# A change to a kernel

A Trainium2 kernel in raw Bass. Each change is traced through the code before it is run; then its result is given, and at the end why.

## The inputs

From the reference program:

~~~python
kernel_name = 'mk_xattn_ffn_d2_seqx_r8_b44a02'
~~~

The reference program's inputs, by name, type and shape:

~~~text
x: float32 [64, 64, 128]
ctx_1024: float32 [64, 64, 128]
mask_1x1xSxS2_ik0: int32 [1, 1, 64, 64]
mask_BxSxS2_ik1: int32 [64, 64, 64]
L0_xattn_w_q: float32 [128, 128]
L0_xattn_w_k: float32 [128, 128]
L0_xattn_w_v: float32 [128, 128]
L0_xattn_w_o: float32 [128, 128]
L0_ffn_w_router: float32 [8, 128]
L0_ffn_w1: float32 [128, 2048]
L0_ffn_w2: float32 [2048, 128]
L1_xattn_wq_kernel: float32 [128, 128]
L1_xattn_wq_bias: float32 [128]
L1_xattn_wk_kernel: float32 [128, 128]
L1_xattn_wk_bias: float32 [128]
L1_xattn_wv_kernel: float32 [128, 128]
L1_xattn_wv_bias: float32 [128]
L1_xattn_wo_kernel: float32 [128, 128]
L1_xattn_wo_bias: float32 [128]
L1_ffn_router_w: float32 [8, 128]
L1_ffn_w1: float32 [8, 128, 512]
L1_ffn_w2: float32 [8, 512, 128]
~~~

## The kernel

This version passes the check below. Parts that the changes do not touch are left out, as marked.

~~~python
import numpy as np
import concourse.bass as bass
from concourse import mybir
from contextlib import ExitStack
F32, F16, BF16 = mybir.dt.float32, mybir.dt.float16, mybir.dt.bfloat16
I32, U32 = mybir.dt.int32, mybir.dt.uint32
ALU, ACT, AX = mybir.AluOpType, mybir.ActivationFunctionType, mybir.AxisListType
B, S, D, H = 64, 64, 128, 16
HD = D // H
P = 128
T = B * S
NT = T // P
SB = 4
ST_TOK = SB * S
STEPS = B // SB
PAIRS = SB // 2
# ... lines 17 to 22 stand in the diff
SLOT_TILES = 72
FU = 8
ROW = D + 2
YROWS = 2 * T
LN_UP = 512.0
W_UP = 2.0 ** 13
DOWN = 2.0 ** -21
# ... lines 30 to 32 left out
        self.sem, self.per = sem, per
    def after(self, n, k=None):
        return n * self.per + (self.per if k is None else k)
def build(nc, a, out):
    ctx = ExitStack()
    with ctx:
        def sb(name, shape, dt=F32):
            return ctx.enter_context(nc.sbuf_tensor(name, shape, dt))
        def ps(name):
            return ctx.enter_context(nc.psum_tensor(name, [P, 512], F32))
        def sem(name):
            return ctx.enter_context(nc.semaphore(name))
        def signal(name, per=1):
            return Signal(sem(name), per)
# ... lines 47 to 49 left out
        rows = sb("rows", [P, NT, ROW])
# ... lines 51 to 54 left out
        ident = cst[:, 0:P]
        headmask = cst[:, P:P + 4]
# ... lines 57 to 61 left out
        upper_b = cstb[:, P:2 * P]
        ones_b = cstb[:, 2 * P:3 * P]
# ... lines 64 to 71 stand in the diff
        w1 = [[sb(f"w1{l}{s}", [P, E * FF[l]], F16) for s in range(2)] for l in range(2)]
        w2 = [[sb(f"w2{l}{s}", [P, E * FT[l] * D], F16) for s in range(2)] for l in range(2)]
        rt_f = sb("rt_f", [P, 2, E])
        NCOL = 19
        amax = sb("amax", [P, NCOL])
        pw = sb("pw", [P, NCOL])
# ... lines 78 to 85 stand in the diff
        biasn0 = sb("biasn0", [P, S], BF16)
        biast0 = sb("biast0", [S, S], BF16)
# ... lines 88 to 93 left out
        half = sb("half", [P, 2])
        xn = sb("xn", [P, 2, D])
# ... lines 96 to 102 stand in the diff
        v_hi = [sb(f"v_hi{p}", [P, SB, HP, 2, HD + 1], F16) for p in range(2)]
        v_lo = [sb(f"v_lo{p}", [P, SB, HP, 2, HD + 1], F16) for p in range(2)]
        nmax = sb("nmax", [P, PAIRS, H])
        nm1 = sb("nm1", [P, PAIRS, H])
        nm3 = sb("nm3", [P, PAIRS, 3, H], BF16)
        nmt = sb("nmt", [3 * H, ST_TOK], BF16)
        p_f = sb("p_f", [P, HP, ST_TOK])
# ... lines 110 to 112 left out
        bias_row, brow_t = p_rows[:, 0:4], p_rows[:, 4:8]
        brow_parts = [p_rows[:, 8:12], p_rows[:, 12:16], p_rows[:, 8:12]]
        p_hi = sb("p_hi", [P, HP, ST_TOK], F16)
        p_lo = sb("p_lo", [P, HP, ST_TOK], F16)
        rden = sb("rden", [P, PAIRS, H])
        o = sb("o", [P, PAIRS, D])
        o_hi = sb("o_hi", [P, ST_TOK], F16)
        o_lo = sb("o_lo", [P, ST_TOK], F16)
        r_hi = sb("r_hi", [P, ST_TOK], F16)
        r_lo = sb("r_lo", [P, ST_TOK], F16)
        top8 = sb("top8", [P, 2, E])
        top8i = sb("top8i", [P, 2, E], U32)
# ... lines 125 to 144 left out
        h_lo = [p_lo[:, 2 * p:2 * p + 2, :].rearrange("p h t -> p (h t)") for p in range(2)]
        ys = [p_f[:, 4 + p // 2, (p % 2) * D:(p % 2 + 1) * D] for p in range(FU)]
        dst = sb("dst", [P, FU], U32)
# ... lines 148 to 154 stand in the diff
        N_FFW = 5
        ld_ffw = [sem(f"ld_ffw{i}") for i in range(N_FFW)]
# ... lines 157 to 162 left out
        ln1 = signal("ln1", 7)
        rs1 = signal("rs1")
# ... lines 165 to 175 stand in the diff
        vl = signal("vl", 2)
        s_mm = signal("s_mm", 4)
        mx = signal("mx", 4)
        nms = signal("nms", 4)
        nt_mm = signal("nt_mm")
        nt_ev = signal("nt_ev")
        st_mm = signal("st_mm", 4)
# ... lines 183 to 189 stand in the diff
        oo_mm = signal("oo_mm")
        xr = signal("xr")
        ln2 = signal("ln2", 7)
        rs2 = signal("rs2")
        kept = signal("kept")
        kept2 = signal("kept2", 2)
        rt_mm = signal("rt_mm")
        rt_hi = signal("rt_hi")
        rt_lo = signal("rt_lo")
        lg_mm = signal("lg_mm")
        top = signal("top", 4)
# ... lines 201 to 219 left out
        CTX, WQ, WK, WV, WO, WR, W1, W2 = 0, (1, 8), (2, 9), (3, 10), (4, 11), (5, 12), (6, 13), (7, 14)
        BQ, BK, BV, BO = 15, 16, 17, 18
        ESC, KAPV, OSC, RSC, GSC, HS, YSC, BKS, BQS, BOS = range(10)
# ... lines 223 to 232 left out
        def wait_step(eng, sig, l, j, k=None):
            if isinstance(j, int):
                j = min(j, STEPS - 1)
                if l * STEPS + j < 0:
                    return
            eng.wait_ge(sig.sem, sig.after(l * STEPS + j, k))
        def apart(eng):
            eng.sem_inc(passed, 1)
# ... lines 241 to 248 left out
        def in_range(j):
            return not isinstance(j, int) or 0 <= j < STEPS
# ... lines 251 to 253 left out
        def prologue_sync(sp):
# ... lines 255 to 261 left out
            sp.dma_start(stage[:, 2048:4096].rearrange("p (k d) -> p k d", d=D), w_dram[0, "w2"]).then_inc(ld_ffw[1], 16)
            sp.wait_ge(pre_dve, mark["stage_used0"])
            sp.dma_start(stage[:, :].rearrange("p (e h) -> p e h", e=E), w_dram[1, "w1"]).then_inc(ld_ffw[2], 16)
            sp.wait_ge(pre_dve, mark["stage_used1"])
            sp.dma_start(stage[:, :].rearrange("p (k d) -> p k d", d=D), w_dram[1, "w2"]).then_inc(ld_ffw[3], 16)
# ... lines 267 to 272 left out
        def prologue_act_loads(act):
            act.dma_start(cst[:, :], a["const_f32"]).then_inc(ld["cst"], 16)
            act.dma_start(cst_f, a["const_tables"]).then_inc(ld["cst"], 16)
            for i, k in enumerate(("bq", "bk", "bv", "bo")):
                act.dma_start(bias_col[:, i:i + 1], a[k].rearrange("(p a) -> p a", a=1)).then_inc(ld["bias"], 16)
                for r in range(3):
                    act.dma_start(bias_row[r:r + 1, i, :], a[k].rearrange("(a n) -> a n", a=1)).then_inc(ld["bias"], 16)
# ... lines 280 to 284 left out
        def scales(c, cols):
# ... lines 286 to 295 left out
            c(nc.vector.tensor_scalar(scl[:, lo:hi], scl[:, lo:hi], W_UP, None, ALU.mult))
            c.wait()
        ATTN_W = [(w, l, n + 4 * l, c) for l in range(2) for n, (w, c) in enumerate(((wq, WQ), (wk, WK), (wv, WV), (wo, WO)))]
# ... lines 299 to 313 stand in the diff
            c(nc.vector.memset(half[:, :], -0.5))
            c(nc.vector.memset(bv_col[:, :], 0.0))
# ... lines 316 to 327 left out
            dve.wait_ge(ld["bias"], 16 * 16)
# ... lines 329 to 331 left out
            dve.wait_ge(ld["ctx"], 16)
# ... lines 333 to 343 left out
            for n, (w, l, m, col) in enumerate(ATTN_W):
                dve.wait_ge(pre_act, NT // 4 + n + 1)
                hi, src = dst_src(w, l, 0, m)
                lo, _ = dst_src(w, l, 1, m)
                c(nc.vector.scalar_tensor_tensor(out=lo, in0=src, scalar=scl[:, col[l]:col[l] + 1], in1=hi,
                                                 op0=ALU.mult, op1=ALU.subtract))
            for l in range(2):
                dve.wait_ge(pre_act, NT // 4 + 8 + l + 1)
# ... lines 352 to 362 stand in the diff
                def product(k, xs_, f, l=l):
                    c(nc.vector.tensor_tensor(col(k), xs_[0], xs_[1], ALU.mult))
# ... lines 365 to 375 left out
                c(nc.vector.tensor_scalar(col(RSC), pc["r"], 1.0 / (LN_UP * W_UP), None, ALU.mult))
                product(BKS, [sc_["c"], sc_["k"]], 1.0)
                c(nc.vector.tensor_scalar(col(BQS), sc_["q"], LN_UP, None, ALU.mult))
# ... lines 379 to 416 stand in the diff
            c.wait()
            mark["attn_ready"] = c.n
# ... lines 419 to 476 left out
        def prologue_pe(pe):
            pe.wait_ge(ld["ctx"], 16)
            pe.wait_ge(ld["cst"], 32)
            for u in range(NT // 4):
# ... lines 481 to 484 left out
                last.then_inc(pre_pe, 1)
            pe.wait_ge(pre_dve, mark["biasn0"])
            nc.tensor.transpose(W[0][0:S, 0:S // 2].bitcast(BF16), biasn0[0:S, :], ident_b[0:S, 0:S]).then_inc(pre_pe, 1)
            pe.wait_ge(pre_dve, mark["biasn1"])
            for u in range(NT // 8):
                if u >= 2:
                    pe.wait_ge(pre_act, NT // 4 + 10 + 4 + 1 + u - 1)
                for t in range(8):
                    last = nc.tensor.transpose(W[1 + u % 2][0:S, t * S:(t + 1) * S].bitcast(BF16), biasn1[:, 8 * u + t, :], ident_b)
                last.then_inc(pre_pe, 1)
# ... lines 495 to 498 left out
        def attn_pe(pe, l):
            def scores(j, p):
                for u in range(4):
                    pair, hf_ = u // 2, u % 2
                    bank = SC[u % 2]
# ... lines 504 to 513 stand in the diff
                    for gl in range(2):
                        g = 2 * hf_ + gl
                        for b2 in range(2):
                            b = 2 * pair + b2
                            last = nc.tensor.matmul(
                                bank[b2 * S:(b2 + 1) * S, gl * 256:(gl + 1) * 256].rearrange("p (h k) -> p h k", k=S),
                                kq[p][:, g, ST_TOK + b * S:ST_TOK + (b + 1) * S],
                                kbd[p][:, g, b], start=False, stop=True, skip_group_check=True)
                    last.then_inc(s_mm.sem, 1)
            def transposed_scores(j, p, u):
                bank = SCT[u % 2]
                if u >= 2:
                    wait_step(pe, ex, l, j, 2 * (u - 1))
                else:
                    wait_step(pe, ex, l, j - 1, 2 * (u + 3))
                if u == 0:
                    wait_step(pe, nt_ev, l, j)
                if l == 0:
                    msk = biast0[:, :].unsqueeze(1).to_broadcast([S, 2 * SB, S])
                    o_ = bank[:, :].rearrange("p (r q) -> p r q", q=S)
                else:
                    msk = biast1[:, bass.ds(j * ST_TOK, ST_TOK)].unsqueeze(1).to_broadcast([S, 2, ST_TOK])
                    o_ = bank[:, :].rearrange("p (r q) -> p r q", r=2)
                apart(pe)
                nc.tensor.matmul(o_, dup_b, msk, start=True, stop=True)
                for v in range(2):
                    hp = 2 * u + v
                    g, hh = hp // 2, hp % 2
                    for b in range(SB):
                        nc.tensor.matmul(bank[:, v * ST_TOK + b * S:v * ST_TOK + (b + 1) * S],
                                         kbd[p][:, g, b, 2 * hh:2 * hh + 2].rearrange("p h k -> p (h k)"),
                                         kq[p][:, g, ST_TOK + b * S:ST_TOK + (b + 1) * S], start=False, stop=True,
                                         skip_group_check=True)
                    last = nc.tensor.matmul(bank[:, v * ST_TOK:(v + 1) * ST_TOK], sel_b[:, hp, :], nmt[:, :],
# ... lines 548 to 566 stand in the diff
                    last = nc.tensor.transpose(bank[:, t * P:(t + 1) * P], src(t), ident)
                last.then_inc(sig.sem, 1)
            def proj(out_, pairs_):
                for k, (lhs, rhs) in enumerate(pairs_):
# ... lines 571 to 708 stand in the diff
                apart(dve)
                for t in range(2):
                    nc.vector.bn_stats(stat[:, which, t, :], src(t)).then_inc(sig.sem, 1)
                for t in range(2):
                    dve.wait_ge(sig.sem, sig.after(l * STEPS + j, t + 1))
                    apart(dve)
                    nc.vector.bn_aggr(mv[:, which, t, :], stat[:, which, t, :]).then_inc(sig.sem, 1)
                dve.wait_ge(sig.sem, sig.after(l * STEPS + j, 4))
                nc.vector.tensor_scalar(ve[:, which, :], mv[:, which, :, 1], 1e-5, None, ALU.add).then_inc(sig.sem, 1)
            def norm(sig, rsig, which, src, dst_, l_, j):
                wait_step(dve, rsig, l, j)
                for t in range(2):
                    nc.vector.tensor_scalar(dst_(t), src(t), mv[:, which, t, 0:1], rs[:, which, t:t + 1],
                                            ALU.subtract, ALU.mult).then_inc(sig.sem, 1)
            def ln1_stats(j):
                stats(ln1, 0, lambda t: x[:, j * PAIRS + t, :], l, j)
            def ln1_norm(j):
                wait_step(dve, xt_mm, l, j - 1)
# ... lines 727 to 736 stand in the diff
                                                SC[u % 2][:, :].rearrange("p (h k) -> p h k", k=S), AX.X, ALU.max,
                                                negate=True).then_inc(mx.sem, 1)
                    wait_step(dve, mx, l, j)
                    wait_step(dve, nt_mm, l, j - 1)
                    nc.vector.tensor_copy(nm3[:, :, 0, :], nmax[:, :, :]).then_inc(nms.sem, 1)
                    wait_step(dve, nms, l, j, 1)
                    nc.vector.tensor_tensor(nm1[:, :, :], nmax[:, :, :], nm3[:, :, 0, :], ALU.subtract).then_inc(nms.sem, 1)
                    wait_step(dve, nms, l, j, 2)
# ... lines 745 to 814 stand in the diff
        def attn_pool(pool, l):
            def power(which, lsig, rsig, j):
                wait_step(pool, lsig, l, j, 5)
                nc.gpsimd.tensor_tensor(rs[:, which, :], ve[:, which, :], half[:, :], ALU.pow).then_inc(rsig.sem, 1)
# ... lines 819 to 841 stand in the diff
            def step(ins):
                c(ins)
# ... lines 844 to 913 left out
        LAG_G, LAG_H, LAG_D, LAG_Y = 2, 3, 4, 5
        def tiles(eng, body, before=None):
# ... lines 916 to 1167 left out
~~~

## The check

Each version is built for the chip and then run in the instruction-level simulator with its race detector on. The run must end, and the outputs must be finite and agree with the reference within bounds. A version can fail by a data race, a semaphore race, a deadlock, NaN or inf, wrong values, a read of memory that it has not written, or a refusal by the build. The simulator fills memory that was never written with NaN and refuses most reads of bytes that still belong to an earlier tile.

## Change 1, to the kernel above

~~~diff
--- before.py
+++ after.py
@@ -17,6 +17,7 @@
 G = 4
 HPG = H // G
 HP = H // 2
+STACK = 4
 E = 8
 FF = (256, 512)
 FT = tuple(f // P for f in FF)
@@ -64,8 +65,8 @@
         dup_b = cstb[0:S, 3 * P:4 * P]
         sel_b = cstb[0:3 * H, 5 * P:].rearrange("r (h m) -> r h m", h=HP)
         stage = sb("stage", [P, 4096])
-        wq = [[sb(f"wq{l}{s}", [P, G, 4, 32], F16) for s in range(2)] for l in range(2)]
-        wk = [[sb(f"wk{l}{s}", [P, G, 4, 32], F16) for s in range(2)] for l in range(2)]
+        wq = [[sb(f"wq{l}{s}", [P, D], F16) for s in range(2)] for l in range(2)]
+        wk = [[sb(f"wk{l}{s}", [P, D], F16) for s in range(2)] for l in range(2)]
         wv = [[sb(f"wv{l}{s}", [P, D], F16) for s in range(2)] for l in range(2)]
         wo = [[sb(f"wo{l}{s}", [P, D], F16) for s in range(2)] for l in range(2)]
         wr = [[sb(f"wr{l}{s}", [P, E], F16) for s in range(2)] for l in range(2)]
@@ -78,8 +79,7 @@
         scl = sb("scl", [P, NCOL])
         der = sb("der", [P, 2, 12])
         bias_col = sb("bias_col", [P, 4])
-        bstk = sb("bstk", [3, 2, G, 4, 32], BF16)
-        bo_b = sb("bo_b", [3, D], BF16)
+        bias3 = sb("bias3", [3, 3, D], BF16)
         bv_col = sb("bv_col", [P, 2])
         mask0 = sb("mask0", [P, S], I32)
         mask1 = stage[:, 0:NT * S].bitcast(I32)
@@ -96,7 +96,9 @@
         xn2 = sb("xn2", [P, 2, D])
         x_hi = sb("x_hi", [P, ST_TOK], F16)
         x_lo = sb("x_lo", [P, ST_TOK], F16)
+        nat = sb("nat", [P, 2, 2 * ST_TOK], F16)
         kq = [sb(f"kq{p}", [P, G, 2 * ST_TOK], F16) for p in range(2)]
+        pick = sb("pick", [P, 4, G, STACK, 32], F16)
         kbd = [sb(f"kbd{p}", [P, G, SB, HPG, S], F16) for p in range(2)]
         cd_hi = sb("cd_hi", [P, SB, 2, S], F16)
         cd_lo = sb("cd_lo", [P, SB, 2, S], F16)
@@ -148,7 +150,8 @@
         YT = 4
         yb = [stage[:, p * 2 * YT * D:(p + 1) * 2 * YT * D].rearrange("p (t k d) -> p t k d", k=2, d=D) for p in range(2)]
         fill = stage[:, 2048:2048 + ROW]
-        W = [ps(f"W{i}") for i in range(4)]
+        W01 = ctx.enter_context(nc.psum_tensor("W01", [P, 1024], F32))
+        W = [W01[:, 0:512], W01[:, 512:1024], ps("W2"), ps("W3")]
         SC = [ps(f"SC{i}") for i in range(2)]
         SCT = [ps(f"SCT{i}") for i in range(2)]
         ld = {k: sem("ld_" + k) for k in ("ctx", "x", "cst", "attn", "bias", "m0", "m1")}
@@ -165,11 +168,13 @@
         xt_mm = signal("xt_mm")
         xt_hi = signal("xt_hi")
         xt_lo = signal("xt_lo")
-        kq_mm = signal("kq_mm", G)
-        kq_hi = signal("kq_hi", G)
-        kq_lo = signal("kq_lo", 2 * G)
+        kq_mm = signal("kq_mm")
+        kq_hi = signal("kq_hi")
+        kq_lo = signal("kq_lo")
+        sk_mm = signal("sk_mm", G)
+        sk_ev = signal("sk_ev", G)
         kb_v = signal("kb_v", 3 * G)
-        kb_a = signal("kb_a", G)
+        kb_p = signal("kb_p", G)
         cdup = signal("cdup", 2)
         v_mm = signal("v_mm")
         vh = signal("vh", 2)
@@ -183,7 +188,7 @@
         ex = signal("ex", 8)
         pl = signal("pl", 4)
         pv_mm = signal("pv_mm")
-        pvn = signal("pvn", 2)
+        pvn = signal("pvn", 4)
         ot_mm = signal("ot_mm")
         ot_hi = signal("ot_hi")
         ot_lo = signal("ot_lo")
@@ -299,15 +304,10 @@
         FFW = [(w1, 0, W1, 0, 2048), (w2, 0, W2, 2048, 4096), (w1, 1, W1, 0, 4096), (w2, 1, W2, 0, 4096)]
         def dst_src(w, l, s, n):
             src = attn_f[:, n, :]
-            if w in (wq, wk):
-                return w[l][s][:, :, 0, :], src.rearrange("p (g c) -> p g c", g=G)
             return w[l][s][:, :], src
         def prologue_dve(dve):
             c = Chain(dve, pre_dve)
-            for l in range(2):
-                for s in range(2):
-                    c(nc.vector.memset(wq[l][s][:, :, :, :], 0.0))
-                    c(nc.vector.memset(wk[l][s][:, :, :, :], 0.0))
+            c(nc.vector.memset(pick[:, :, :, :, :], 0.0))
             for p in range(2):
                 c(nc.vector.memset(v_hi[p][:, :, :, :, :], 0.0))
                 c(nc.vector.memset(v_lo[p][:, :, :, :, :], 0.0))
@@ -352,11 +352,10 @@
                 c(nc.vector.scalar_tensor_tensor(out=wr[l][1][:, :], in0=rt_f[:, l, :], scalar=scl[:, WR[l]:WR[l] + 1],
                                                  in1=wr[l][0][:, :], op0=ALU.mult, op1=ALU.subtract))
             c.wait()
-            for l in range(2):
-                for s in range(2):
-                    for w in (wq, wk):
-                        for r in (1, 2):
-                            c(nc.vector.tensor_copy(w[l][s][:, :, r, :], w[l][s][:, :, 0, :]))
+            eye = ident.rearrange("p (g x) -> p g x", g=G)
+            for b_, blocks in enumerate(((0, 1), (2,), (0, 2), (1,))):
+                for k in blocks:
+                    c(nc.vector.tensor_copy(pick[:, b_, :, k, :], eye))
             for l in range(2):
                 def col(k, l=l):
                     return der[:, l, k:k + 1]
@@ -379,38 +378,26 @@
                 product(BOS, [col(KAPV), sc_["o"]], 1.0)
             c(nc.vector.tensor_tensor(bv_col[:, 1:2], bias_col[:, 2:3], der[:, 1, KAPV:KAPV + 1], ALU.mult))
             dve.wait_ge(ld["cst"], 32)
-            for i, k in ((0, BQS), (1, BKS), (3, BOS)):
-                c(nc.vector.tensor_scalar(brow_parts[0][:, i, :], bias_row[:, i, :], der[0:3, 1, k:k + 1], None, ALU.mult))
+            for n, (i, k) in enumerate(((0, BQS), (1, BKS), (3, BOS))):
+                dstb, t3 = bias3[:, n, :], brow_t[:, i, :]
+                part = brow_parts[0][:, i, :]
+                c(nc.vector.tensor_scalar(part, bias_row[:, i, :], der[0:3, 1, k:k + 1], None, ALU.mult))
                 c.wait()
-                part = brow_parts[0][:, i, :]
                 for r in range(3):
-                    dstb = bo_b[:, :] if i == 3 else bstk[:, i, :, 3, :]
-                    c(nc.vector.tensor_copy(dstb, part if i == 3 else part.rearrange("p (g c) -> p g c", g=G)))
+                    c(nc.vector.tensor_copy(dstb, part))
                     c.wait()
                     if r == 0:
-                        c(nc.vector.tensor_scalar(brow_t[:, i, :], dstb if i == 3 else dstb, ident[0:3, 0:1], None, ALU.mult)
-                          if i == 3 else nc.vector.tensor_scalar(brow_t[:, i, :].rearrange("p (g c) -> p g c", g=G), dstb,
-                                                                 ident[0:3, 0:1], None, ALU.mult))
+                        c(nc.vector.tensor_scalar(t3, dstb, ident[0:3, 0:1], None, ALU.mult))
                     else:
-                        t3 = brow_t[:, i, :] if i == 3 else brow_t[:, i, :].rearrange("p (g c) -> p g c", g=G)
                         c(nc.vector.scalar_tensor_tensor(out=t3, in0=dstb, scalar=ident[0:3, r:r + 1], in1=t3,
                                                          op0=ALU.mult, op1=ALU.add))
                     c.wait()
                     if r < 2:
                         nxt = brow_parts[r + 1][:, i, :]
-                        if i == 3:
-                            c(nc.vector.tensor_tensor(nxt, part, dstb, ALU.subtract))
-                        else:
-                            c(nc.vector.tensor_tensor(nxt.rearrange("p (g c) -> p g c", g=G), part.rearrange("p (g c) -> p g c", g=G),
-                                                      dstb, ALU.subtract))
+                        c(nc.vector.tensor_tensor(nxt, part, dstb, ALU.subtract))
                         c.wait()
                         part = nxt
-                if i == 3:
-                    c(nc.vector.tensor_copy(bo_b[:, :], brow_t[:, i, :]))
-                else:
-                    c(nc.vector.memset(bstk[:, i, :, 3, :], 0.0))
-                    for r in range(3):
-                        c(nc.vector.tensor_copy(bstk[:, i, :, r, :], brow_t[:, i, :].rearrange("p (g c) -> p g c", g=G)))
+                c(nc.vector.tensor_copy(dstb, t3))
             dve.wait_ge(ld["m0"], 32)
             c(nc.vector.tensor_scalar(biasn0[:, :], mask0[:, :], 0.0, MASKED, ALU.is_equal, ALU.mult))
             mark["biasn0"] = c.n
@@ -504,10 +491,10 @@
                     if u >= 2:
                         wait_step(pe, mx, l, j, u - 1)
                     else:
-                        wait_step(pe, mx, l, j - 1, u + 3)
+                        wait_step(pe, sk_ev, l, j, u + 3)
                     if u == 0:
                         wait_step(pe, kb_v, l, j)
-                        wait_step(pe, kb_a, l, j)
+                        wait_step(pe, kb_p, l, j)
                     msk = biasn0[:, :] if l == 0 else biasn1[:, j * PAIRS + pair, :]
                     nc.tensor.matmul(bank[:, :].rearrange("p (h k) -> p h k", k=S), ident_b,
                                      msk.unsqueeze(1).to_broadcast([P, 8, S]), start=True, stop=True)
@@ -548,19 +535,18 @@
                                             start=False, stop=True, skip_group_check=True)
                 last.then_inc(st_mm.sem, 1)
             def weigh(j, p):
-                wait_step(pe, kq_lo, l, j + 1, 2 * G)
                 wait_step(pe, pl, l, j)
-                wait_step(pe, vh, l, j)
-                wait_step(pe, vl, l, j)
+                wait_step(pe, vl, l, j + 1)
+                wait_step(pe, top, l, j - 2)
                 for pair in range(PAIRS):
-                    for b2 in range(2):
-                        b = 2 * pair + b2
-                        for hp in range(HP):
-                            o_ = W[0][b2 * S:(b2 + 1) * S, pair * 144 + hp * 18:pair * 144 + (hp + 1) * 18]
-                            q_ = slice(b * S, (b + 1) * S)
-                            nc.tensor.matmul(o_, p_hi[:, hp, q_], v_hi[p][:, b, hp].rearrange("p a c -> p (a c)"), start=True, stop=False)
-                            nc.tensor.matmul(o_, p_hi[:, hp, q_], v_lo[p][:, b, hp].rearrange("p a c -> p (a c)"), start=False, stop=False)
-                            last = nc.tensor.matmul(o_, p_lo[:, hp, q_], v_hi[p][:, b, hp].rearrange("p a c -> p (a c)"), start=False, stop=True)
+                    for hp in range(HP):
+                        o_ = W[pair][:, 0:288].rearrange("p (b w) -> p b w", b=2)[:, :, hp * 18:(hp + 1) * 18]
+                        q_ = slice(pair * P, (pair + 1) * P)
+                        ph, plo = p_hi[:, hp, q_], p_lo[:, hp, q_]
+                        vh_, vl_ = (v_[p][:, 2 * pair:2 * pair + 2, hp].rearrange("p b a c -> p b (a c)") for v_ in (v_hi, v_lo))
+                        nc.tensor.matmul(o_, ph, vh_, start=True, stop=False)
+                        nc.tensor.matmul(o_, ph, vl_, start=False, stop=False)
+                        last = nc.tensor.matmul(o_, plo, vh_, start=False, stop=True)
                 last.then_inc(pv_mm.sem, 1)
             def transposes(bank, src, sig, n=2):
                 for t in range(n):
@@ -571,138 +557,157 @@
                     last = nc.tensor.matmul(out_, lhs, rhs, start=(k == 0), stop=(k == len(pairs_) - 1))
                 return last
             ones3 = ones_b[0:3, :].unsqueeze(1).to_broadcast([3, 2, P])
-            def kq_unit(j, p, g, bank):
+            def keys_queries(j):
                 c_hi, c_lo = ctx_hi[:, bass.ds(j * ST_TOK, ST_TOK)], ctx_lo[:, bass.ds(j * ST_TOK, ST_TOK)]
                 for w, o0, r_hi_, r_lo_, bi in ((wk, 0, c_hi, c_lo, 1), (wq, ST_TOK, x_hi[:, :], x_lo[:, :], 0)):
-                    w_hi, w_lo = (w[l][s][:, g].rearrange("p r c -> p (r c)") for s in range(2))
-                    ops = [(w_hi, r_hi_), (w_hi, r_lo_), (w_lo, r_hi_)]
-                    last = proj(bank[:, o0:o0 + ST_TOK], ops)
+                    w_hi, w_lo = w[l][0][:, :], w[l][1][:, :]
+                    last = proj(W[2][:, o0:o0 + ST_TOK], [(w_hi, r_hi_), (w_hi, r_lo_), (w_lo, r_hi_)])
                     if l == 1:
-                        last = nc.tensor.matmul(bank[:, o0:o0 + ST_TOK].rearrange("p (a b) -> p a b", a=2),
-                                                bstk[:, bi, g].rearrange("p r c -> p (r c)"), ones3,
-                                                start=False, stop=True, skip_group_check=True)
+                        last = nc.tensor.matmul(W[2][:, o0:o0 + ST_TOK].rearrange("p (a b) -> p a b", a=2),
+                                                bias3[:, bi, :], ones3, start=False, stop=True, skip_group_check=True)
                 last.then_inc(kq_mm.sem, 1)
+            def stack(j, g):
+                if g == 0:
+                    wait_step(pe, kq_lo, l, j)
+                if g >= 2:
+                    wait_step(pe, sk_ev, l, j, g - 1)
+                else:
+                    wait_step(pe, mx, l, j - 1, g + 3)
+                for w in range(2):
+                    o_ = SC[g % 2][:, w * ST_TOK:(w + 1) * ST_TOK]
+                    last = proj(o_, [(pick[:, 2 * w + s_, g].rearrange("p k x -> p (k x)"), nat[:, s_, w * ST_TOK:(w + 1) * ST_TOK])
+                                     for s_ in range(2)])
+                last.then_inc(sk_mm.sem, 1)
             def body(i, p):
                 q = 1 - p
-                if in_range(i - 1):
-                    scores(i - 1, q)
+                if in_range(i):
+                    wait_step(pe, ln1, l, i)
+                    wait_step(pe, kq_lo, l, i - 1)
+                    transposes(W[2], lambda t: xn[:, t, :], xt_mm)
                 if in_range(i - 2):
                     weigh(i - 2, p)
-                if in_range(i):
-                    wait_step(pe, ln1, l, i)
-                    wait_step(pe, vl, l, i - 1)
-                    transposes(W[1], lambda t: xn[:, t, :], xt_mm)
-                if in_range(i - 3):
-                    j = i - 3
-                    wait_step(pe, ln2, l, j)
-                    wait_step(pe, top, l, j - 1)
-                    transposes(W[2], lambda t: xn2[:, t, :], rt_mm)
                 if in_range(i - 1):
-                    j = i - 1
-                    wait_step(pe, nms, l, j)
-                    wait_step(pe, xr, l, j - 2)
+                    wait_step(pe, nms, l, i - 1)
+                    wait_step(pe, xr, l, i - 3)
                     apart(pe)
                     for t in range(2):
                         last = nc.tensor.transpose(W[3][0:3 * H, t * S:(t + 1) * S].bitcast(BF16),
                                                    nm3[:, t].rearrange("p s h -> p (s h)"), ident_b)
                     last.then_inc(nt_mm.sem, 1)
+                if in_range(i):
+                    wait_step(pe, xt_lo, l, i)
+                    keys_queries(i)
+                if in_range(i - 1):
+                    transposed_scores(i - 1, q, 0)
+                if in_range(i):
+                    stack(i, 0)
+                    stack(i, 1)
                 if in_range(i - 2):
-                    j = i - 2
-                    wait_step(pe, pvn, l, j)
+                    wait_step(pe, pvn, l, i - 2)
                     transposes(W[0], lambda t: o[:, t, :], ot_mm)
-                for g in range(G):
-                    if in_range(i):
-                        if g == 0:
-                            wait_step(pe, xt_lo, l, i)
-                            wait_step(pe, st_mm, l, i - 2)
-                        if g == 1:
-                            wait_step(pe, rt_lo, l, i - 3)
-                        if g == 2:
-                            wait_step(pe, nt_ev, l, i - 1)
-                        if g == 3:
-                            wait_step(pe, ot_lo, l, i - 2)
-                        kq_unit(i, p, g, W[(1 + g) % 4])
-                    if in_range(i - 1):
-                        transposed_scores(i - 1, q, g)
-                if in_range(i):
-                    wait_step(pe, kq_lo, l, i, 2)
+                if in_range(i - 3):
+                    wait_step(pe, ln2, l, i - 3)
+                    wait_step(pe, pvn, l, i - 2)
+                    if not in_range(i - 2):
+                        wait_step(pe, top, l, i - 4)
+                    transposes(W[1], lambda t: xn2[:, t, :], rt_mm)
+                if in_range(i - 1):
+                    transposed_scores(i - 1, q, 1)
+                if in_range(i):
+                    stack(i, 2)
+                    stack(i, 3)
+                if in_range(i - 1):
+                    transposed_scores(i - 1, q, 2)
+                if in_range(i):
+                    wait_step(pe, ot_lo, l, i - 2)
                     wait_step(pe, cdup, l, i)
                     for b in range(SB):
                         c_hi, c_lo = (c_[:, b].rearrange("p r k -> p (r k)") for c_ in (cd_hi, cd_lo))
-                        last = proj(W[1][:, b * D:(b + 1) * D], [(c_hi, wv[l][0][:, :]), (c_hi, wv[l][1][:, :]), (c_lo, wv[l][0][:, :])])
+                        last = proj(W[0][:, b * D:(b + 1) * D], [(c_hi, wv[l][0][:, :]), (c_hi, wv[l][1][:, :]), (c_lo, wv[l][0][:, :])])
                     last.then_inc(v_mm.sem, 1)
-                if in_range(i - 3):
-                    j = i - 3
-                    wait_step(pe, rt_lo, l, j)
-                    wait_step(pe, kq_lo, l, j + 3, 4)
-                    for t in range(2):
-                        h_, l_ = r_hi[:, t * P:(t + 1) * P], r_lo[:, t * P:(t + 1) * P]
-                        last = proj(W[2][:, t * E:(t + 1) * E], [(h_, wr[l][0][:, :]), (h_, wr[l][1][:, :]), (l_, wr[l][0][:, :])])
-                    last.then_inc(lg_mm.sem, 1)
                 if in_range(i - 2):
-                    j = i - 2
-                    wait_step(pe, ot_lo, l, j)
-                    wait_step(pe, kq_lo, l, j + 2, 6)
+                    wait_step(pe, ot_lo, l, i - 2)
+                    wait_step(pe, nt_ev, l, i - 1)
                     for t in range(2):
                         h_, l_ = o_hi[:, t * P:(t + 1) * P], o_lo[:, t * P:(t + 1) * P]
                         last = proj(W[3][:, t * D:(t + 1) * D], [(h_, wo[l][0][:, :]), (h_, wo[l][1][:, :]), (l_, wo[l][0][:, :])])
                         if l == 1:
-                            last = nc.tensor.matmul(W[3][:, t * D:(t + 1) * D], ones_b[0:3, :], bo_b[:, :], start=False, stop=True,
+                            last = nc.tensor.matmul(W[3][:, t * D:(t + 1) * D], ones_b[0:3, :], bias3[:, 2, :], start=False, stop=True,
                                                     skip_group_check=True)
                     last.then_inc(oo_mm.sem, 1)
+                if in_range(i - 1):
+                    transposed_scores(i - 1, q, 3)
+                if in_range(i - 3):
+                    wait_step(pe, rt_lo, l, i - 3)
+                    for t in range(2):
+                        h_, l_ = r_hi[:, t * P:(t + 1) * P], r_lo[:, t * P:(t + 1) * P]
+                        last = proj(W[1][:, t * E:(t + 1) * E], [(h_, wr[l][0][:, :]), (h_, wr[l][1][:, :]), (l_, wr[l][0][:, :])])
+                    last.then_inc(lg_mm.sem, 1)
+                if in_range(i):
+                    scores(i, p)
             steps(pe, body)
         def attn_act(act, l):
+            def exponentials(j, g):
+                wait_step(act, st_mm, l, j, g + 1)
+                if g == 0:
+                    wait_step(act, pv_mm, l, j - 1)
+                wait_step(act, pl, l, j - 1, g + 1)
+                src = SCT[g % 2][:, :].rearrange("p (h q) -> p h q", h=2)
+                nc.scalar.activation(p_f[:, 2 * g:2 * g + 2, :], src, ACT.Exp, scale=der[:, l, ESC:ESC + 1]).then_inc(ex.sem, 1)
+                nc.scalar.activation(p_hi[:, 2 * g:2 * g + 2, :], src, ACT.Exp, scale=der[:, l, ESC:ESC + 1]).then_inc(ex.sem, 1)
+            def stack(j, p, g):
+                wait_step(act, sk_mm, l, j, g + 1)
+                if g == 0:
+                    wait_step(act, st_mm, l, j - 2)
+                nc.scalar.activation(kq[p][:, g, :], SC[g % 2][:, :], ACT.Copy).then_inc(sk_ev.sem, 1)
             def body(i, p):
-                q = 1 - p
                 if in_range(i):
                     wait_step(act, xt_mm, l, i)
                     wait_step(act, kq_mm, l, i - 1)
-                    nc.scalar.activation(x_hi[:, :], W[1][:, 0:ST_TOK], ACT.Copy, scale=LN_UP).then_inc(xt_hi.sem, 1)
+                    nc.scalar.activation(x_hi[:, :], W[2][:, 0:ST_TOK], ACT.Copy, scale=LN_UP).then_inc(xt_hi.sem, 1)
+                if in_range(i - 1):
+                    wait_step(act, nt_mm, l, i - 1)
+                    wait_step(act, st_mm, l, i - 2)
+                    nc.scalar.activation(nmt[:, :], W[3][0:3 * H, 0:P].bitcast(BF16), ACT.Copy).then_inc(nt_ev.sem, 1)
+                if in_range(i):
+                    wait_step(act, kq_mm, l, i)
+                    wait_step(act, sk_mm, l, i - 1)
+                    nc.scalar.activation(nat[:, 0, :], W[2][:, :], ACT.Copy, scale=DOWN).then_inc(kq_hi.sem, 1)
+                if in_range(i - 1):
+                    exponentials(i - 1, 0)
+                if in_range(i):
+                    stack(i, p, 0)
+                    stack(i, p, 1)
+                if in_range(i - 2):
+                    wait_step(act, ot_mm, l, i - 2)
+                    wait_step(act, oo_mm, l, i - 3)
+                    nc.scalar.activation(o_hi[:, :], W[0][:, 0:ST_TOK], ACT.Identity, bias=bv_col[:, l:l + 1]).then_inc(ot_hi.sem, 1)
+                if in_range(i - 3):
+                    wait_step(act, rt_mm, l, i - 3)
+                    wait_step(act, lg_mm, l, i - 4)
+                    nc.scalar.activation(r_hi[:, :], W[1][:, 0:ST_TOK], ACT.Copy, scale=LN_UP).then_inc(rt_hi.sem, 1)
+                if in_range(i):
                     wait_step(act, v_mm, l, i - 1)
                     for cd, c_ in ((cd_hi, ctx_hi), (cd_lo, ctx_lo)):
                         src = c_[:, bass.ds(i * ST_TOK, ST_TOK)].rearrange("p (b k) -> p b k", k=S)
                         nc.scalar.activation(cd[:, :, :, :], src.unsqueeze(2).to_broadcast([P, SB, 2, S]), ACT.Copy).then_inc(cdup.sem, 1)
-                if in_range(i - 3):
-                    j = i - 3
-                    wait_step(act, rt_mm, l, j)
-                    wait_step(act, lg_mm, l, j - 1)
-                    nc.scalar.activation(r_hi[:, :], W[2][:, 0:ST_TOK], ACT.Copy, scale=LN_UP).then_inc(rt_hi.sem, 1)
                 if in_range(i - 1):
-                    j = i - 1
-                    wait_step(act, nt_mm, l, j)
-                    wait_step(act, st_mm, l, j - 1)
-                    nc.scalar.activation(nmt[:, :], W[3][0:3 * H, 0:P].bitcast(BF16), ACT.Copy).then_inc(nt_ev.sem, 1)
-                if in_range(i - 2):
-                    j = i - 2
-                    wait_step(act, ot_mm, l, j)
-                    wait_step(act, oo_mm, l, j - 1)
-                    nc.scalar.activation(o_hi[:, :], W[0][:, 0:ST_TOK], ACT.Identity, bias=bv_col[:, l:l + 1]).then_inc(ot_hi.sem, 1)
-                for g in range(G):
-                    if in_range(i):
-                        wait_step(act, kq_mm, l, i, g + 1)
-                        if g == 0:
-                            wait_step(act, st_mm, l, i - 2)
-                        nc.scalar.activation(kq[p][:, g, :], W[(1 + g) % 4][:, :], ACT.Copy, scale=DOWN).then_inc(kq_hi.sem, 1)
-                    if in_range(i - 1):
-                        j = i - 1
-                        wait_step(act, st_mm, l, j, g + 1)
-                        if g == 0:
-                            wait_step(act, pv_mm, l, j - 1)
-                        wait_step(act, pl, l, j - 1, g + 1)
-                        src = SCT[g % 2][:, :].rearrange("p (h q) -> p h q", h=2)
-                        nc.scalar.activation(p_f[:, 2 * g:2 * g + 2, :], src, ACT.Exp, scale=der[:, l, ESC:ESC + 1]).then_inc(ex.sem, 1)
-                        nc.scalar.activation(p_hi[:, 2 * g:2 * g + 2, :], src, ACT.Exp, scale=der[:, l, ESC:ESC + 1]).then_inc(ex.sem, 1)
-                    if in_range(i):
-                        wait_step(act, kq_lo, l, i, 2 * g + 1)
-                        nc.scalar.activation(kbd[p][:, g, :, 3, :], kq[p][:, g, 0:ST_TOK].rearrange("p (b k) -> p b k", k=S), ACT.Copy, scale=headmask[:, 3:4]).then_inc(kb_a.sem, 1)
+                    exponentials(i - 1, 1)
+                if in_range(i):
+                    stack(i, p, 2)
+                    stack(i, p, 3)
+                if in_range(i - 1):
+                    exponentials(i - 1, 2)
                 if in_range(i):
                     wait_step(act, v_mm, l, i)
                     wait_step(act, pv_mm, l, i - 2)
                     for h2 in range(2):
                         hs = slice(h2 * S, (h2 + 1) * S)
-                        src = W[1][hs, :].rearrange("p (b h a c) -> p (b h) a c", b=SB, a=2, c=HD)[:, :, h2, :]
+                        src = W[0][hs, :].rearrange("p (b h a c) -> p (b h) a c", b=SB, a=2, c=HD)[:, :, h2, :]
                         nc.scalar.activation(v_hi[p][hs].rearrange("p b h a c -> p (b h) a c")[:, :, h2, 0:HD], src, ACT.Copy,
                                              scale=DOWN).then_inc(vh.sem, 1)
+                if in_range(i - 1):
+                    exponentials(i - 1, 3)
             steps(act, body)
         def attn_dve(dve, l):
             def stats(sig, which, src, l_, j):
@@ -727,10 +732,80 @@
                 norm(ln1, rs1, 0, lambda t: x[:, j * PAIRS + t, :], lambda t: xn[:, t, :], l, j)
             def lo_of(out_, in0, s_, in1, sig, op0=ALU.mult):
                 nc.vector.scalar_tensor_tensor(out=out_, in0=in0, scalar=s_, in1=in1, op0=op0, op1=ALU.subtract).then_inc(sig.sem, 1)
+            def heads_apart(j, p, g):
+                wait_step(dve, sk_ev, l, j, g + 1)
+                for h in range(3):
+                    nc.vector.tensor_scalar(kbd[p][:, g, :, h, :], kq[p][:, g, 0:ST_TOK].rearrange("p (b k) -> p b k", k=S), headmask[:, h:h + 1], None,
+                                            ALU.mult).then_inc(kb_v.sem, 1)
             def body(i, p):
-                q = 1 - p
-                if in_range(i - 1):
-                    j = i - 1
+                if in_range(i):
+                    wait_step(dve, xt_hi, l, i)
+                    lo_of(x_lo[:, :], W[2][:, 0:ST_TOK], LN_UP, x_hi[:, :], xt_lo)
+                if in_range(i - 2):
+                    j = i - 2
+                    wait_step(dve, pv_mm, l, j)
+                    num = [W01[b2 * S:(b2 + 1) * S, :].rearrange("p (r w) -> p r w", r=PAIRS)[:, :, b2 * 144:(b2 + 1) * 144]
+                           .rearrange("p r (h c) -> p r h c", c=HD + 1) for b2 in range(2)]
+                    rows_of = [slice(b2 * S, (b2 + 1) * S) for b2 in range(2)]
+                    for b2 in range(2):
+                        nc.vector.reciprocal(rden[rows_of[b2], :, :], num[b2][:, :, :, HD]).then_inc(pvn.sem, 1)
+                    wait_step(dve, ot_mm, l, j - 1)
+                    for b2 in range(2):
+                        wait_step(dve, pvn, l, j, b2 + 1)
+                        nc.vector.tensor_tensor(o[rows_of[b2], :, :].rearrange("p r (h c) -> p r h c", c=HD), num[b2][:, :, :, 0:HD],
+                                                rden[rows_of[b2], :, :].unsqueeze(3).to_broadcast([S, PAIRS, H, HD]), ALU.mult).then_inc(pvn.sem, 1)
+                if in_range(i):
+                    wait_step(dve, kq_hi, l, i)
+                    lo_of(nat[:, 1, :], W[2][:, :], DOWN, nat[:, 0, :], kq_lo)
+                if in_range(i + 1):
+                    ln1_stats(i + 1)
+                if in_range(i - 2):
+                    wait_step(dve, ot_hi, l, i - 2)
+                    lo_of(o_lo[:, :], W[0][:, 0:ST_TOK], bv_col[:, l:l + 1], o_hi[:, :], ot_lo, ALU.add)
+                if in_range(i - 3):
+                    wait_step(dve, rt_hi, l, i - 3)
+                    lo_of(r_lo[:, :], W[1][:, 0:ST_TOK], LN_UP, r_hi[:, :], rt_lo)
+                if in_range(i):
+                    heads_apart(i, p, 0)
+                    heads_apart(i, p, 1)
+                if in_range(i + 1):
+                    ln1_norm(i + 1)
+                if in_range(i):
+                    heads_apart(i, p, 2)
+                    heads_apart(i, p, 3)
+                if in_range(i - 2):
+                    j = i - 2
+                    wait_step(dve, oo_mm, l, j)
+                    xj = x[:, bass.ds(j * PAIRS, 2), :].rearrange("p t d -> p (t d)")
+                    nc.vector.scalar_tensor_tensor(out=xj, in0=W[3][:, 0:ST_TOK], scalar=der[:, l, OSC:OSC + 1], in1=xj,
+                                                   op0=ALU.mult, op1=ALU.add).then_inc(xr.sem, 1)
+                    wait_step(dve, xr, l, j)
+                    stats(ln2, 1, lambda t: x[:, j * PAIRS + t, :], l, j)
+                if in_range(i):
+                    wait_step(dve, vh, l, i)
+                    for h2 in range(2):
+                        hs = slice(h2 * S, (h2 + 1) * S)
+                        src = W[0][hs, :].rearrange("p (b h a c) -> p (b h) a c", b=SB, a=2, c=HD)[:, :, h2, :]
+                        hi, lo = (v_[p][hs].rearrange("p b h a c -> p (b h) a c")[:, :, h2, 0:HD] for v_ in (v_hi, v_lo))
+                        lo_of(lo, src, DOWN, hi, vl)
+                if in_range(i - 2):
+                    j = i - 2
+                    wait_step(dve, rt_mm, l, j - 1)
+                    wait_step(dve, kept, l, j - 1)
+                    norm(ln2, rs2, 1, lambda t: x[:, j * PAIRS + t, :], lambda t: xn2[:, t, :], l, j)
+                if in_range(i - 3):
+                    j = i - 3
+                    wait_step(dve, lg_mm, l, j)
+                    wait_step(dve, kept2, l, j - 1)
+                    for t in range(2):
+                        apart(dve)
+                        nc.vector.max(top8[:, t, :], W[1][:, t * E:(t + 1) * E]).then_inc(top.sem, 1)
+                    for t in range(2):
+                        wait_step(dve, top, l, j, t + 1)
+                        apart(dve)
+                        nc.vector.max_index(top8i[:, t, :], top8[:, t, :], W[1][:, t * E:(t + 1) * E]).then_inc(top.sem, 1)
+                if in_range(i):
+                    j = i
                     for u in range(4):
                         wait_step(dve, s_mm, l, j, u + 1)
                         nc.vector.tensor_reduce(nmax[:, u // 2, 8 * (u % 2):8 * (u % 2) + 8],
@@ -745,70 +820,6 @@
                     nc.vector.tensor_copy(nm3[:, :, 1, :], nm1[:, :, :]).then_inc(nms.sem, 1)
                     wait_step(dve, nms, l, j, 3)
                     nc.vector.tensor_tensor(nm3[:, :, 2, :], nm1[:, :, :], nm3[:, :, 1, :], ALU.subtract).then_inc(nms.sem, 1)
-                if in_range(i - 2):
-                    j = i - 2
-                    num = W[0][:, 0:288].rearrange("p (r h c) -> p r h c", r=PAIRS, c=HD + 1)
-                    wait_step(dve, pv_mm, l, j)
-                    nc.vector.reciprocal(rden[:, :, :], num[:, :, :, HD]).then_inc(pvn.sem, 1)
-                    wait_step(dve, pvn, l, j, 1)
-                    wait_step(dve, ot_mm, l, j - 1)
-                    nc.vector.tensor_tensor(o[:, :, :].rearrange("p r (h c) -> p r h c", c=HD), num[:, :, :, 0:HD],
-                                            rden[:, :, :].unsqueeze(3).to_broadcast([P, PAIRS, H, HD]), ALU.mult).then_inc(pvn.sem, 1)
-                if in_range(i):
-                    wait_step(dve, xt_hi, l, i)
-                    lo_of(x_lo[:, :], W[1][:, 0:ST_TOK], LN_UP, x_hi[:, :], xt_lo)
-                if in_range(i - 3):
-                    wait_step(dve, rt_hi, l, i - 3)
-                    lo_of(r_lo[:, :], W[2][:, 0:ST_TOK], LN_UP, r_hi[:, :], rt_lo)
-                if in_range(i + 1):
-                    ln1_stats(i + 1)
-                if in_range(i - 2):
-                    wait_step(dve, ot_hi, l, i - 2)
-                    lo_of(o_lo[:, :], W[0][:, 0:ST_TOK], bv_col[:, l:l + 1], o_hi[:, :], ot_lo, ALU.add)
-                for g in range(G):
-                    if in_range(i):
-                        wait_step(dve, kq_hi, l, i, g + 1)
-                        bank = W[(1 + g) % 4]
-                        k_ = kq[p][64:96, g, 0:ST_TOK]
-                        q_ = kq[p][32:64, g, ST_TOK:]
-                        lo_of(k_, bank[64:96, 0:ST_TOK], DOWN, k_, kq_lo)
-                        lo_of(q_, bank[32:64, ST_TOK:], DOWN, q_, kq_lo)
-                        wait_step(dve, kq_lo, l, i, 2 * g + 1)
-                        for h in range(3):
-                            nc.vector.tensor_scalar(kbd[p][:, g, :, h, :], kq[p][:, g, 0:ST_TOK].rearrange("p (b k) -> p b k", k=S), headmask[:, h:h + 1], None,
-                                                    ALU.mult).then_inc(kb_v.sem, 1)
-                if in_range(i):
-                    wait_step(dve, vh, l, i)
-                    for h2 in range(2):
-                        hs = slice(h2 * S, (h2 + 1) * S)
-                        src = W[1][hs, :].rearrange("p (b h a c) -> p (b h) a c", b=SB, a=2, c=HD)[:, :, h2, :]
-                        hi, lo = (v_[p][hs].rearrange("p b h a c -> p (b h) a c")[:, :, h2, 0:HD] for v_ in (v_hi, v_lo))
-                        lo_of(lo, src, DOWN, hi, vl)
-                if in_range(i - 3):
-                    j = i - 3
-                    wait_step(dve, lg_mm, l, j)
-                    wait_step(dve, kept2, l, j - 1)
-                    for t in range(2):
-                        apart(dve)
-                        nc.vector.max(top8[:, t, :], W[2][:, t * E:(t + 1) * E]).then_inc(top.sem, 1)
-                        wait_step(dve, top, l, j, 2 * t + 1)
-                        apart(dve)
-                        nc.vector.max_index(top8i[:, t, :], top8[:, t, :], W[2][:, t * E:(t + 1) * E]).then_inc(top.sem, 1)
-                if in_range(i - 2):
-                    j = i - 2
-                    wait_step(dve, oo_mm, l, j)
-                    xj = x[:, bass.ds(j * PAIRS, 2), :].rearrange("p t d -> p (t d)")
-                    nc.vector.scalar_tensor_tensor(out=xj, in0=W[3][:, 0:ST_TOK], scalar=der[:, l, OSC:OSC + 1], in1=xj,
-                                                   op0=ALU.mult, op1=ALU.add).then_inc(xr.sem, 1)
-                    wait_step(dve, xr, l, j)
-                    stats(ln2, 1, lambda t: x[:, j * PAIRS + t, :], l, j)
-                if in_range(i + 1):
-                    ln1_norm(i + 1)
-                if in_range(i - 2):
-                    j = i - 2
-                    wait_step(dve, rt_mm, l, j - 1)
-                    wait_step(dve, kept, l, j - 1)
-                    norm(ln2, rs2, 1, lambda t: x[:, j * PAIRS + t, :], lambda t: xn2[:, t, :], l, j)
             ln1_stats(0)
             ln1_norm(0)
             steps(dve, body)
@@ -819,23 +830,30 @@
             def body(i, p):
                 if in_range(i + 1):
                     power(0, ln1, rs1, i + 1)
-                if in_range(i - 1):
-                    j = i - 1
-                    wait_step(pool, pv_mm, l, j - 1)
-                    for u in range(4):
+                for u in range(4):
+                    if in_range(i - 1):
+                        j = i - 1
+                        if u == 0:
+                            wait_step(pool, pv_mm, l, j - 1)
                         wait_step(pool, ex, l, j, 2 * u + 2)
                         nc.gpsimd.tensor_tensor(p_lo[:, 2 * u:2 * u + 2, :], p_f[:, 2 * u:2 * u + 2, :],
                                                 p_hi[:, 2 * u:2 * u + 2, :], ALU.subtract).then_inc(pl.sem, 1)
+                    if u in (0, 1) and in_range(i):
+                        for g in (2 * u, 2 * u + 1):
+                            wait_step(pool, sk_ev, l, i, g + 1)
+                            apart(pool)
+                            nc.gpsimd.tensor_scalar(kbd[p][:, g, :, 3, :], kq[p][:, g, 0:ST_TOK].rearrange("p (b k) -> p b k", k=S), headmask[:, 3:4], None,
+                                                    ALU.mult).then_inc(kb_p.sem, 1)
+                    if u == 2 and in_range(i - 2):
+                        power(1, ln2, rs2, i - 2)
+                if in_range(i - 2):
+                    wait_step(pool, ln2, l, i - 2)
+                    nc.gpsimd.tensor_copy(rows[:, bass.ds((i - 2) * PAIRS, 2), 0:D], xn2[:, :, :]).then_inc(kept.sem, 1)
                 if in_range(i - 3):
                     j = i - 3
                     wait_step(pool, top, l, j)
                     nc.gpsimd.tensor_copy(lg8[:, bass.ds(j * PAIRS, 2), :], top8[:, :, :]).then_inc(kept2.sem, 1)
                     nc.gpsimd.tensor_copy(ix8[:, bass.ds(j * PAIRS, 2), :], top8i[:, :, :]).then_inc(kept2.sem, 1)
-                if in_range(i - 2):
-                    j = i - 2
-                    power(1, ln2, rs2, j)
-                    wait_step(pool, ln2, l, j)
-                    nc.gpsimd.tensor_copy(rows[:, bass.ds(j * PAIRS, 2), 0:D], xn2[:, :, :]).then_inc(kept.sem, 1)
             power(0, ln1, rs1, 0)
             steps(pool, body)
         def route_dve(dve, l, c):
~~~

### Trace

1. The hunks, in order.
   - `STACK = 4`.
   - `wq`/`wk` become `[P, D]`; `bias3` replaces `bstk` and `bo_b`; `nat` and `pick` are new.
   - PSUM: `W01` (1024 fp32) supplies W[0] and W[1].
   - Signals: `kq_*` per 1, new `sk_mm`/`sk_ev`/`kb_p`, `kb_a` gone, `pvn` per 4.
   - Prologue: zeroed `pick`, then `eye` copied into its blocks; the bias split is flattened.
   - PE, ACT, DVE and Pool bodies are reordered. Stacking goes through SC; `weigh` writes W[0] and W[1].

2. Space. `wq`/`wk` save 8 x 768 = 6144 bytes. The bias tiles go from 2304 to 768. `nat` is 2048 and `pick` 4096. Net is 1536 bytes less per partition. PSUM is 2+1+1+2+2 = 8 banks, as many as before.

3. Is `ident` loaded before the `eye` copies? The printed `dve.wait_ge(ld["cst"], 32)` stands after them. Earlier, though, DVE waits `pre_act` >= NT//4+8+l+1. PE waits `cst` 32 before its context transposes. The ACT lines joining `pre_pe` to `pre_act` are left out, but PE reuses W banks on `pre_act` counts offset by NT//4, which fits ACT evacuating those transposes. The chain holds as far as printed. The `pick` memset comes many waits earlier.

4. Does `pick` rebuild the old stack? `pick[p,b_,g,k,x] = ident[p,32g+x]` for the chosen k. Keys: hi in blocks 0 and 1, lo in 2. Queries: hi in 0 and 2, lo in 1. The products are hi*hi, hi*lo, lo*hi, as the removed code formed them. Block 3 is zero on both sides. Each sum is one f16 value times 1 plus zeros, so the ACT Copy to f16 is exact.

5. Bias: n=0,1,2 are BQS, BKS, BOS; `keys_queries` uses bi=1 for `wk` and 0 for `wq`, `oo` uses 2. `t3` row r collects part r by the identity column, and the last copy follows a `c.wait()`. Third-part storage reuses `brow_parts[0]` after its last reader. The values match the old ones.

6. `weigh` shapes. `ph` is [128, 128 queries of two batches]; `vh_` is [128, 2, 18]; output is W[pair], columns b*144 + hp*18. A row of batch b2 is valid only in columns b2*144 onward. DVE's `num[b2]` takes exactly rows b2*64.. and columns b2*144..+144 in both banks. Off-diagonal columns are finite and unread. Each `start=True` clears bits of the whole bank, but the preceding hp triple is complete, and the Trainium skill's PSUM page says data stays. The DVE pattern is 64 partitions by [2,16,8] over two banks, which the advanced-details page permits for one instruction.

7. W[0] and W[1] before `weigh(i-2)`: last W[0] readers are `vh`/`vl` of i-1, closed by `wait_step(pe, vl, l, j + 1)`; DVE waited `vh` first. Last W[1] readers are `max`/`max_index` of i-4, closed by `top, l, j - 2`. `pl(j)` follows `ex`, so p_hi and p_lo are ready.

8. What guards `v(1)` on W[0], when `weigh(-1)` does not run? At i=1, PE first waits `nms(0)` for the nm3 transposes. DVE issues `nms(0)` after `vl(0)`, and `vl(0)` itself waited `vh(0)`. The PSUM page calls VectorE strict FIFO, and this is an earlier read before a later completion, not a read-after-write. This guard is indirect but present.

9. Remaining W order at i=5.
   - W[0]: `weigh(3)`, `ot(3)` after all four `pvn`, `v(5)` after `ot_lo(3)`.
   - W[1]: `weigh(3)`, `rt(2)` after `pvn(3)`, `lg(2)` after `rt_lo(2)`, `top(2)`.
   - W[2]: `xt(5)` after `kq_lo(4)`; keys and queries after `xt_lo(5)`; ACT then DVE read in `kq_hi`, `kq_lo` order.
   - W[3]: nt(4) after `xr(2)`; `oo(3)` after `nt_ev(4)`.
   No two engines meet in a bank there.

10. SC banks. `stack(i,0)` waits `mx(i-1,3)`, the reader of scores u=2; `stack(i,1)` waits 4. g=2,3 wait `sk_ev` 1,2. Scores u=0,1 wait `sk_ev` 3,4; u=2,3 wait `mx` 1,2. All name the same parity bank.

11. SBUF reuse. ACT writes `nat` hi after `sk_mm(i-1)`; DVE lo follows `kq_hi`. ACT writes `kq[p]` after `st_mm(i-2)`; DVE and Pool readers of that copy were waited on by `scores(i-2)` through `kb_v` and `kb_p`. The new `kbd` writers wait `sk_ev`, which sits behind the same `st_mm`. Pool's slice h=3 is disjoint from DVE's h=0..2; its operands are all SBUF. V tiles: `pv_mm(i-2)` before `vh`, then `vl`.

12. Small DVE chains. `rden` half b2 is awaited with `pvn` b2+1. `top`: max t gives 1 and 2, and `max_index` t waits t+1; four increments. `xn2` is overwritten after `rt_mm(j-1)` and `kept(j-1)`.

13. Deadlock? PE: ST0, stack 0-1, ot, rt, ST1, stack 2-3, ST2, v, oo, ST3, lg, scores. ACT: exp0, evacuate 0-1, o_hi, r_hi, cdup, exp1, evacuate 2-3, exp2, vh, exp3. Each ACT item follows its PE source; ST2 needs exp0 and ST3 needs exp1. DVE: num, nat lo, o_lo, r_lo, heads, xr, ln2 stats, vl, norm, top, mx. Pool's `power(1)` follows ex 6 (exp2) and ln2 stats; stats need oo, which needs ST2, not exp3. No cycle.

14. Ends. At i=16, `vl(15)` exists; at i=17, `weigh(15)` clamps `vl(16)` to 15, and `nt_ev(16)` to 15. At i=18, no weigh runs, so `if not in_range(i - 2)` adds `top(14)` before W[1]. At layer 1, i=0, negative steps map to layer 0 counts already reached; the layer change itself is left out.

15. Weighing. No printed line leaves an access unordered, a value changed or a cycle. The riskiest new access is `weigh` into W[1] beside the router and W[0] beside the values; `wait_step(pe, vl, l, j + 1)` and `wait_step(pe, top, l, j - 2)` close it. What remains is the indirect guard of step 8 and the hidden lines using W and the prologue chain. The forecast is a pass.

Verdict before the run: it passes the check (chance of passing: 80 in 100).

### Result

The version passed the check.

## Why change 1 passed

A near version failed with a data race:

~~~text
PsumBankConflict: PSUM bank conflict (core 0): PE WRITE(W01) and the earlier DVE READ(W01) both use PSUM bank 1, partitions 0-31, and nothing orders them: the earlier instruction is DVE instruction #927 and engine PE is only synchronized with DVE instructions through #925.
Prior Instruction I-1247 : DVE Max out=[dt.float32@top8_set+8:[[16, 128], [1, 8]]] in=[dt.float32@W01_set+520:[[1024, 128], [1, 8]]]  update:S[top]++1
[cut]
~~~

From that version to this one:

~~~diff
--- before.py
+++ after.py
@@ -609,4 +609,6 @@
                     wait_step(pe, ln2, l, i - 3)
                     wait_step(pe, pvn, l, i - 2)
+                    if not in_range(i - 2):
+                        wait_step(pe, top, l, i - 4)
                     transposes(W[1], lambda t: xn2[:, t, :], rt_mm)
                 if in_range(i - 1):
~~~

The place most easily broken is the PE write of W[1] by `transposes(W[1], lambda t: xn2[:, t, :], rt_mm)` at the end of a layer. While a weigh runs, `weigh(i-2)` executes earlier in the same body and waits `wait_step(pe, top, l, j - 2)`, that is top(i-4), so the router maxima of step i-4 have left W[1].

With STEPS = 16, i = 18 is the only trip where `in_range(i - 3)` holds and `in_range(i - 2)` does not. There PE has only ln2(15) and pvn, clamped to 15. In DVE body 17 the ln2 norm stands before `nc.vector.max` of step 14, so ln2(15) can be complete while those maxima still read W[1]. The added `if not in_range(i - 2): wait_step(pe, top, l, i - 4)` asks for top(14): count 60 in layer 0, 124 in layer 1.

The near version lacks just those two lines. Its message names that pair: PE writing W01 bank 1 against a DVE Max reading W01 at +520 = 512 + 8, the t = 1 logits, with PE synchronized only through #925, likely the last norm. The rule, from message and the skill's PSUM page alike, is that two engines on one bank and quadrant must be ordered; on a chip this could be a collision, if the two accesses overlap in time.

The trace in hindsight. Step 14 decided it: it names i = 18 as the trip without a weigh, and top(14) as the wait added before W[1]; the near run shows that without it the bank is contested. Step 15 named `weigh` as the riskiest access, not this line, though its top wait is the same protection on the other trips. Recounted: 6144, 2304, 768 and 1536 bytes and the 8 banks hold. Step 3 rested on left-out ACT lines, and steps 14 and 15 leave the layer change unseen; the pass settles those for the simulator only.

To carry over. When a PSUM bank's reuse wait sits inside a pipeline stage that is skipped on the last trips, check that a later writer of that bank still waits for the previous reader on those trips.
